# A change to a kernel

A Trainium2 kernel in Tile. Each change is traced through the code before it is run; then its result is given, and at the end why.

## The kernel

This version passes the check below.

~~~python
from contextlib import ExitStack
from itertools import chain
import numpy as np
import concourse.bass as bass
import concourse.tile as tile
from concourse import mybir
from concourse._compat import with_exitstack
from concourse.masks import make_identity
F32 = mybir.dt.float32
F32R = mybir.dt.float32r
AF = mybir.ActivationFunctionType
ALU = mybir.AluOpType
AX = mybir.AxisListType
P = 128
S = 1024
NT = S // P
DQ = 512
NQ = DQ // P
DC = 384
NC_ = DC // P
H = 16
HD0 = 64
INNER = H * HD0
NPAIR = INNER // P
HD1 = 32
NGRP = DQ // P
EPS = 1e-5
EPS_L2 = 1e-12
QB = 256
BUFS = {"stk": 5, "qst": 4, "e4": 8, "wo": 2, "os": 1, "hT": 4, "w": 2, "w3": 3, "raw": 1, "f0": 1, "f1": 2, "p4": 4, "in": 2}
R0, R1 = (0.5, 0), 1.3
SCALE1 = float(np.sqrt(np.float32(HD1)))
@with_exitstack
def xattn_kernel(ctx: ExitStack, tc: tile.TileContext, a: dict, out: bass.AP):
    nc = tc.nc
    x, c = a["x"], a["ctx_768"]
    B = x.shape[0]
    const = ctx.enter_context(tc.tile_pool(name="const", bufs=1))
    sb = ctx.enter_context(tc.tile_pool(name="sb", bufs=2))
    dram = ctx.enter_context(tc.tile_pool(name="dram", bufs=1, space=bass.MemoryType.DRAM))
    psum = ctx.enter_context(tc.tile_pool(name="psum", bufs=2, space=bass.MemoryType.PSUM))
    halves = []
    def bank(name, tag):
        if tag == "s":
            if not halves:
                two = psum.tile([P, 2, 512], F32, tag=tag, name=name)
                halves.extend((two[:, 1, :], two[:, 0, :]))
            return halves.pop()
        return psum.tile([P, 512], F32, tag=tag, bufs={"pe": 3, "acc": 1}[tag], name=name)
    def pair_(name, tag, dt=F32):
        return sb.tile([P, 2, 512], dt, tag=tag, bufs=BUFS[tag], name=name)
    def one(name, tag):
        return sb.tile([P, 512], F32, tag=tag, bufs=BUFS[tag], name=name)
    ident = const.tile([P, P], F32, name="ident")
    make_identity(nc, ident)
    ones = const.tile([P, HD0], F32, name="ones")
    nc.gpsimd.memset(ones, 1.0)
    nhalf = const.tile([P, 16], F32, name="nhalf")
    nc.gpsimd.memset(nhalf, -0.5)
    cols = const.tile([P, 3, NQ], F32, name="cols")
    for i, n in enumerate(("gamma", "beta", "norm_w")):
        nc.scalar.dma_start(cols[:, i, :], a[n])
    bo = const.tile([P, DQ], F32, name="bo")
    nc.scalar.dma_start(bo, a["bo"].partition_broadcast(P))
    cos = const.tile([P, NT, HD1], F32, name="cos")
    nc.scalar.dma_start(cos, a["cos"])
    sin = const.tile([P, NT, HD1], F32, name="sin")
    nc.scalar.dma_start(sin, a["sin"])
    def move(o, i):
        nc.sync.dma_start(o.bitcast(F32), i.bitcast(F32))
    def rsqrt(o, v):
        nc.gpsimd.tensor_tensor(o, v, nhalf[:, : v.shape[1]], ALU.pow)
    def split(hi, lo, src):
        nc.scalar.copy(hi, src)
        nc.vector.tensor_sub(lo, src, hi)
    kept = {}
    def weight(b, name, i, tag, j=0):
        key = f"{name}_{i}_{j}"
        w = pair_(f"w_{key}_{b}", tag, F32R)
        if key not in kept:
            raw = one(f"raw_{key}", "raw")
            if name in ("Wq", "Wk"):
                n = NQ if name == "Wq" else NC_
                src = a[name][:, i * P : (i + 1) * P].rearrange("(n p) m -> p n m", p=P)
                nc.sync.dma_start(raw[:, : n * P].rearrange("p (n m) -> p n m", n=n), src)
            else:
                n = 4
                nc.sync.dma_start(raw, a[name][i * P : (i + 1) * P, j * 512 : (j + 1) * 512])
            split(w[:, 0, : n * P], w[:, 1, : n * P], raw[:, : n * P])
            kept[key] = dram.tile([P, 2, n * P], F32R, name=f"d_{key}")
            move(kept[key], w[:, :, : n * P])
        else:
            move(w[:, :, : kept[key].shape[2]], kept[key])
        return w
    def product(pp, terms):
        n = len(terms)
        for i, (lh, ll, rh, rl) in enumerate(terms):
            nc.tensor.matmul(pp, lh, rh, start=i == 0, stop=False)
            nc.tensor.matmul(pp, lh, rl, start=False, stop=False)
            nc.tensor.matmul(pp, ll, rh, start=False, stop=i == n - 1)
    def by_columns(w, m, rhs, n):
        s = [slice(k * m, (k + 1) * m) for k in range(n)]
        return [(w[:, 0, s[k]], w[:, 1, s[k]], *rhs[k]) for k in range(n)]
    def rotated(b, t, pp, dst, name, tag, acc):
        hd = HD1 // 2
        def heads(ap):
            return ap.rearrange("p (h d) -> p h d", d=HD1)
        def spread(ap):
            return ap.to_broadcast([P, H, ap.shape[2]])
        c_, s_ = cos[:, t : t + 1, :], sin[:, t : t + 1, :]
        uw = pair_(f"{name}_uw", tag)
        u, w = uw[:, 0, :], uw[:, 1, :]
        nc.vector.tensor_mul(heads(u), heads(pp), spread(c_))
        nc.vector.tensor_mul(heads(w)[:, :, :hd], heads(pp)[:, :, hd:], spread(s_[:, :, :hd]))
        nc.vector.tensor_mul(heads(w)[:, :, hd:], heads(pp)[:, :, :hd], spread(s_[:, :, hd:]))
        nc.gpsimd.tensor_add(u, u, w)
        nc.scalar.activation(w, u, AF.Square)
        ss = sb.tile([P, H], F32, tag="ss", bufs=4, name=f"{name}_s")
        nc.vector.tensor_reduce(ss, heads(w), AX.X, ALU.add)
        sm = sb.tile([P, H], F32, tag="sm", bufs=4, name=f"{name}_m")
        nc.vector.tensor_scalar_max(sm, ss, EPS_L2 * EPS_L2)
        ri = sb.tile([P, H], F32, tag="ri", bufs=4, name=f"{name}_r")
        rsqrt(ri, sm)
        nc.vector.tensor_mul(heads(w), heads(u), ri.unsqueeze(2).to_broadcast([P, H, HD1]))
        def rest():
            pt = bank(f"{name}_t", acc)
            for g in range(NGRP):
                nc.tensor.transpose(pt[:, g * P : (g + 1) * P], w[:, g * P : (g + 1) * P], ident)
            hl = pair_(f"{name}_hl", tag, F32R)
            split(hl[:, 0, :], hl[:, 1, :], pt)
            for i in range(2):
                move(
                    dst[i, :, :, t * P : (t + 1) * P].rearrange("g p s -> p g s"),
                    hl[:, i, :].rearrange("p (g s) -> p g s", g=NGRP),
                )
        return rest
    def norm_T(b, h, layer, xt, tag, hTtag, acc):
        n = f"{layer}_{b}_{h}"
        rs = sb.tile([P, 4], F32, tag=f"rs{layer}", bufs=2, name=f"rs{n}")
        ve = sb.tile([P, 4], F32, tag=f"ve{layer}", bufs=2, name=f"ve{n}")
        mv = sb.tile([P, 4, 2], F32, tag=f"mv{layer}", bufs=2, name=f"mv{n}")
        if layer == 0:
            xh = xt
            for t in range(4):
                st = sb.tile([P, 6], F32, tag="st", bufs=2, name=f"st{n}_{t}")
                nc.vector.bn_stats(st, xt[t])
                nc.vector.bn_aggr(mv[:, t, :], st)
            nc.vector.tensor_scalar(ve, mv[:, :, 1], 1.0, EPS, ALU.mult, ALU.add)
            rsqrt(rs, ve)
            for t in range(4):
                nc.vector.tensor_scalar(xh[t], xt[t], mv[:, t, 0:1], rs[:, t : t + 1], ALU.subtract, ALU.mult)
        else:
            xp = [pair_(f"xh{n}_{t}", tag) for t in range(2)]
            xh = [xp[t // 2][:, t % 2, :] for t in range(4)]
            for t in range(4):
                nc.scalar.activation(xh[t], xt[t], AF.Square, accum_out=mv[:, t, 0:1])
            nc.vector.tensor_scalar(ve, mv[:, :, 0], 1.0 / DQ, EPS, ALU.mult, ALU.add)
            rsqrt(rs, ve)
            for t in range(4):
                nc.vector.tensor_scalar_mul(xh[t], xt[t], rs[:, t : t + 1])
        def rest(res):
            for k in range(NQ):
                pp = bank(f"pth{n}_{k}", acc)
                for t in range(4):
                    nc.tensor.transpose(pp[:, t * P : (t + 1) * P], xh[t][:, k * P : (k + 1) * P], ident)
                hT = pair_(f"hT{n}_{k}", hTtag, F32R)
                full = one(f"hf{n}_{k}", f"f{layer}")
                if layer == 0:
                    nc.vector.tensor_scalar(full, pp, cols[:, 0, k : k + 1], cols[:, 1, k : k + 1], ALU.mult, ALU.add)
                else:
                    nc.vector.tensor_scalar_mul(full, pp, cols[:, 2, k : k + 1])
                split(hT[:, 0, :], hT[:, 1, :], full)
                res.append((hT[:, 0, :], hT[:, 1, :]))
        return rest
    class Given:
        def __init__(g, b):
            g.layer0 = False
            g.q0 = [dram.tile([2, P, S], F32R, name=f"q0_{b}_{p}") for p in range(NPAIR)]
            g.k0 = [dram.tile([2, P, S], F32R, name=f"k0_{b}_{p}") for p in range(NPAIR)]
            g.v0 = dram.tile([P, NT, INNER], F32, name=f"v0_{b}")
            g.k1 = dram.tile([2, NGRP, P, S], F32R, name=f"k1_{b}")
            g.v1 = dram.tile([P, NT, DQ], F32, name=f"v1_{b}")
    def given(b, g):
        def keep(pp, dst, h, name):
            hl = pair_(name, "p4", F32R)
            split(hl[:, 0, :], hl[:, 1, :], pp)
            move(dst[:, :, h * 512 : (h + 1) * 512].rearrange("i p s -> p i s"), hl)
        def load(src, h, width, name):
            tiles = [pair_(f"{name}_{b}_{h}_{t}", "in") for t in range(2)]
            for t in range(2):
                r0 = (4 * h + 2 * t) * P
                nc.sync.dma_start(tiles[t][:, :, :width], src[b, r0 : r0 + 2 * P, :].rearrange("(t p) d -> p t d", p=P))
            return [tiles[t // 2][:, t % 2, :] for t in range(4)]
        ct = []
        raw = [load(c, h, DC, "c") for h in range(2)]
        yield
        for h in range(2):
            hi = sb.tile([P, NC_, 512], F32R, tag="ctx", bufs=4, name=f"ch_{b}_{h}")
            lo = sb.tile([P, NC_, 512], F32R, tag="ctx", bufs=4, name=f"cl_{b}_{h}")
            for k in range(NC_):
                pp = bank(f"ptc_{b}_{h}_{k}", "pe")
                for t in range(4):
                    nc.tensor.transpose(pp[:, t * P : (t + 1) * P], raw[h][t][:, k * P : (k + 1) * P], ident)
                split(hi[:, k, :], lo[:, k, :], pp)
            ct.append([(hi[:, k, :], lo[:, k, :]) for k in range(NC_)])
            yield
        hT = [[], []]
        def norm(h):
            later = norm_T(b, h, 0, load(x, h, DQ, "x0"), None, "hT", "pe")
            yield
            later(hT[h])
            yield
        def K():
            for p in range(NPAIR):
                w = weight(b, "Wk", p, "w")
                for h in range(2):
                    pp = bank(f"pk_{b}_{p}_{h}", "pe")
                    product(pp, by_columns(w, P, ct[h], NC_))
                    keep(pp, g.k0[p], h, f"k0_{b}_{p}_{h}")
                    yield
        def Q(h):
            for p in range(NPAIR):
                w = weight(b, "Wq", p, "w")
                pp = bank(f"pq_{b}_{p}_{h}", "pe")
                product(pp, by_columns(w, P, hT[h], NQ))
                keep(pp, g.q0[p], h, f"q0_{b}_{p}_{h}")
                yield
        def tokens(name, j, finish):
            w = [weight(b, name, k, "w3", j) for k in range(NC_)]
            for t in range(NT):
                pp = bank(f"p{name}_{b}_{j}_{t}", "pe")
                s = slice((t % 4) * P, (t % 4 + 1) * P)
                c_ = ct[t // 4]
                product(pp, [(c_[k][0][:, s], c_[k][1][:, s], w[k][:, 0, :], w[k][:, 1, :]) for k in range(NC_)])
                yield from finish(t, pp)
        def keep_v(dst, name):
            two = [None]
            def finish(t, pp):
                if t % 2 == 0:
                    two[0] = pair_(f"{name}_{t}", "p4")
                nc.any.tensor_copy(two[0][:, t % 2, :], pp)
                if t % 2 == 1:
                    nc.sync.dma_start(dst[:, t - 1 : t + 1, :], two[0])
                yield
            return finish
        def V(j):
            return tokens("Wv", j, keep_v(g.v0[:, :, j * 512 : (j + 1) * 512], f"v0_{b}_{j}"))
        def K1():
            rest = []
            def finish(t, pp):
                rest.append(rotated(b, t, pp, g.k1, f"k1_{b}_{t}", "p4", "pe"))
                yield
                if t:
                    rest[t - 1]()
            yield from tokens("wkv", 0, finish)
            yield
            rest[-1]()
        V1 = tokens("wkv", 1, keep_v(g.v1, f"v1_{b}"))
        n0, n1 = norm(0), norm(1)
        k0 = K()
        run(n0, 1)
        for i in range(16):
            if i == 6:
                run(n0, 1)
                yield
                run(n1, 1)
            run(k0, 1)
            yield
        if b == 0:
            yield from turns(Q(0), V(0))
            run(n1, 1)
            yield from turns(Q(1), V(1))
            g.layer0 = True
            yield from K1()
            yield from V1
        else:
            yield from turns(Q(0), K1())
            yield from V(0)
            run(n1, 1)
            yield from turns(Q(1), chain(V(1), V1))
            g.layer0 = True
    def stack0(src, heads, tok, order, name, tag):
        s = sb.tile([P, len(heads), tok.stop - tok.start], F32R, tag=tag, bufs=BUFS[tag], name=name)
        r = slice(heads[0] * HD0, (heads[-1] + 1) * HD0)
        for i, part in enumerate(order):
            move(s[i * HD0 : (i + 1) * HD0], src[part, r, tok].rearrange("(j d) s -> d j s", d=HD0))
        return s
    def attend0(b, g, xt):
        for t in range(NT):
            xt.append(sb.tile([P, DQ], F32, tag="x", bufs=8, name=f"x_{b}_{t}"))
            nc.sync.dma_start(xt[t], x[b, t * P : (t + 1) * P, :])
            nc.gpsimd.tensor_add(xt[t], xt[t], bo)
        for p in range(NPAIR):
            yield from pair0(b, p, g, xt)
    def pair0(b, p, g, xt):
        n = f"{b}_{p}"
        ks = [stack0(g.k0[p], (j,), slice(0, S), (0, 1), f"ks_{n}_{j}", "stk") for j in range(2)]
        v = sb.tile([P, NT, P], F32, tag="v", bufs=2, name=f"v_{n}")
        nc.sync.dma_start(v, g.v0[:, :, p * P : (p + 1) * P])
        wo = weight(b, "Wo", p, "wo")
        r = [slice(j * HD0, (j + 1) * HD0) for j in range(2)]
        for qb in range(S // QB):
            if qb % 2 == 0:
                tok = slice(qb * QB, (qb + 2) * QB)
                qs = [stack0(g.q0[p], (0, 1), tok, (o, 1 - o), f"q{o}_{n}_{qb}", "qst") for o in range(2)]
            eT = [
                [sb.tile([P, 4, QB], F32, tag="e4", bufs=BUFS["e4"], name=f"eT_{n}_{qb}_{j}_{g_}") for g_ in range(2)]
                for j in range(2)
            ]
            rT = None
            for i in range(QB // P):
                q0 = (qb % 2) * QB + i * P
                rb = sb.tile([P, P], F32, tag="rb", bufs=2, name=f"rb_{n}_{qb}_{i}")
                li = sb.tile([P, 2], F32, tag="li", bufs=4, name=f"li_{n}_{qb}_{i}")
                for j in range(2):
                    sc = psum.tile([P, S], F32, tag="s", name=f"s0_{n}_{qb}_{i}_{j}")
                    for o in range(2):
                        for kb in range(2):
                            nc.tensor.matmul(
                                sc[:, kb * 512 : (kb + 1) * 512],
                                qs[o][:, j, q0 : q0 + P],
                                ks[j][:, 0, kb * 512 : (kb + 1) * 512],
                                start=o == 0,
                                stop=o == 1,
                            )
                    m = sb.tile([P, 1], F32, tag="m", bufs=4, name=f"m_{n}_{qb}_{i}_{j}")
                    nc.vector.tensor_reduce(m, sc, AX.X, ALU.max, negate=True)
                    e = sb.tile([P, S], F32, tag="e4", bufs=BUFS["e4"], name=f"e0_{n}_{qb}_{i}_{j}")
                    l = sb.tile([P, 1], F32, tag="l", bufs=4, name=f"l_{n}_{qb}_{i}_{j}")
                    nc.scalar.activation(e, sc, AF.Exp, bias=m, accum_out=l)
                    nc.vector.reciprocal(li[:, j : j + 1], l)
                    nc.gpsimd.tensor_scalar(rb[:, r[j]], ones, li[:, j : j + 1], HD0**-0.5, ALU.mult, ALU.mult)
                    for g_ in range(2):
                        pp = bank(f"pe_{n}_{qb}_{i}_{j}_{g_}", "pe")
                        for k in range(4):
                            nc.tensor.transpose(
                                pp[:, k * P : (k + 1) * P], e[:, (4 * g_ + k) * P : (4 * g_ + k + 1) * P], ident
                            )
                        to = eT[j][g_][:, :, i * P : (i + 1) * P]
                        of = pp.rearrange("p (k q) -> p k q", q=P)
                        if g_ == 0:
                            nc.vector.tensor_copy(to, of)
                        else:
                            nc.scalar.copy(to, of)
                rT = rT if i else bank(f"rT_{n}_{qb}", "pe")
                nc.tensor.transpose(
                    rT[:, i * P : (i + 1) * P], rb, ident
                )
            vals = one(f"vals_{n}_{qb}", "f1")[:, :QB]
            nc.scalar.copy(vals, rT[:, :QB])
            av = bank(f"av_{n}_{qb}", "acc")
            for k in range(NT):
                for j in range(2):
                    nc.tensor.matmul(
                        av[r[j], :QB], v[:, k, r[j]], eT[j][k // 4][:, k % 4, :], start=k == 0, stop=k == NT - 1
                    )
            nc.vector.tensor_mul(vals, av[:, :QB], vals)
            vs = sb.tile([P, 2, QB], F32R, tag="vs", bufs=2, name=f"vs_{n}_{qb}")
            split(vs[:, 0, :], vs[:, 1, :], vals)
            add_projection(vs, wo, xt[qb * 2 : qb * 2 + 2], f"po0_{n}_{qb}")
            yield
    def add_projection(vs, w, xt, name, tag="acc", first=0):
        for i, x_ in enumerate(xt, first):
            pp = bank(f"{name}_{i}", tag)
            s = slice(i * P, (i + 1) * P)
            product(pp, [(vs[:, 0, s], vs[:, 1, s], w[:, 0, :], w[:, 1, :])])
            nc.vector.tensor_add(x_, x_, pp)
    def turns(*steps):
        steps = list(steps)
        while steps:
            for s in list(steps):
                if next(s, "end") == "end":
                    steps.remove(s)
                else:
                    yield
    def query1(b, xt, qd):
        w = [weight(b, "wq", k, "e4") for k in range(NQ)]
        rest = []
        for h in range(2):
            hT = []
            later = norm_T(b, h, 1, xt[4 * h : 4 * h + 4], "qst", "e4", "s")
            yield
            later(hT)
            yield
            for t in range(4):
                pp = bank(f"pq1_{b}_{h}_{t}", "s")
                s = slice(t * P, (t + 1) * P)
                product(pp, [(hT[k][0][:, s], hT[k][1][:, s], w[k][:, 0, :], w[k][:, 1, :]) for k in range(NQ)])
                rest.append(rotated(b, 4 * h + t, pp, qd, f"q1_{b}_{h}_{t}", "qst", "s"))
                yield
                if len(rest) > 1:
                    rest.pop(0)()
        yield
        rest.pop(0)()
    def stack1(src, g, heads, tok, is_k, name, tag):
        s = sb.tile([P, len(heads), tok.stop - tok.start], F32R, tag=tag, bufs=BUFS[tag], name=name)
        r = slice(heads[0] * HD1, (heads[-1] + 1) * HD1)
        for i in range(4):
            part = i // 2 if is_k else i % 2
            move(s[i * HD1 : (i + 1) * HD1], src[part, g, r, tok].rearrange("(j d) s -> d j s", d=HD1))
        return s
    def attend1(b, qd, kd, vd, xt):
        last = None
        for g in range(NGRP):
            n = f"{b}_{g}"
            ks = [stack1(kd, g, (j,), slice(0, S), True, f"k1s_{n}_{j}", "stk") for j in range(4)]
            v = sb.tile([P, NT, P], F32, tag="v", bufs=2, name=f"v1_{n}")
            nc.sync.dma_start(v, vd[:, :, g * P : (g + 1) * P])
            wo = weight(b, "wout", g, "wo")
            for qb in range(2):
                tok = slice(qb * 512, (qb + 1) * 512)
                qs = [stack1(qd, g, (2 * u, 2 * u + 1), tok, False, f"q1s_{n}_{qb}_{u}", "qst") for u in range(2)]
                av = bank(f"av1_{n}_{qb}", "acc")
                es = [pair_(f"es_{n}_{qb}_{u}", "e4") for u in range(2)]
                for k in range(NT):
                    for u in range(2):
                        e = es[u] if k == 0 else pair_(f"e1_{n}_{qb}_{k}_{u}", "e4")
                        sc = psum.tile([P, 2, 512], F32, tag="s", name=f"s1_{n}_{qb}_{k}_{u}")
                        for j in range(2):
                            kj = ks[2 * u + j][:, 0, k * P : (k + 1) * P]
                            nc.tensor.matmul(sc[:, j, :], kj, qs[u][:, j, :], start=True, stop=True)
                        nc.scalar.activation(e, sc, AF.Exp, scale=SCALE1)
                        for j in range(2):
                            r = slice((2 * u + j) * HD1, (2 * u + j + 1) * HD1)
                            nc.tensor.matmul(av[r, :], v[:, k, r], e[:, j, :], start=k == 0, stop=k == NT - 1)
                        if k:
                            nc.vector.tensor_add(es[u], es[u], e)
                    if last and next(last, "end") == "end":
                        last = None
                    yield
                last = finish1(n, qb, es, av, wo, xt)
        for _ in last:
            yield
        for t in range(NT):
            nc.sync.dma_start(out[b, t * P : (t + 1) * P, :], xt[t])
    def finish1(n, qb, es, av, wo, xt):
        o = one(f"o_{n}_{qb}", "f1")
        nc.scalar.copy(o, av)
        yield
        sums = bank(f"l1_{n}_{qb}", "pe")
        for j in range(4):
            nc.tensor.matmul(
                sums[j * HD1 : (j + 1) * HD1, :], ones[:, :HD1], es[j // 2][:, j % 2, :], start=True, stop=True
            )
        rc = one(f"rc_{n}_{qb}", "f1")
        nc.vector.reciprocal(rc, sums)
        nc.vector.tensor_mul(o, o, rc)
        vs = pair_(f"os_{n}_{qb}", "os", F32R)
        split(vs[:, 0, :], vs[:, 1, :], o)
        yield
        yield
        for i in range(2):
            add_projection(vs, wo, xt[qb * 4 + 2 * i : qb * 4 + 2 * i + 2], f"po1_{n}_{qb}", "pe", 2 * i)
            yield
    def run(steps, n):
        for _ in range(n):
            next(steps, None)
    def layer1(b, g, xt):
        qd = dram.tile([2, NGRP, P, S], F32R, name=f"q1_{b}")
        yield from query1(b, xt, qd)
        yield from attend1(b, qd, g.k1, g.v1, xt)
    def both(main, side, ratio):
        due = 0.0
        for _ in main:
            due += ratio
            while due >= 1:
                due -= 1
                next(side, None)
    batches = [Given(b) for b in range(B)]
    todo = [given(b, g) for b, g in enumerate(batches)]
    while not batches[0].layer0:
        next(todo[0])
    for b, g in enumerate(batches):
        xt = []
        nxt = todo[b + 1] if b + 1 < B else iter(())
        both(attend0(b, g, xt), chain(todo[b], nxt), R0[b > 0])
        for _ in todo[b]:
            pass
        both(layer1(b, g, xt), nxt, R1)
def _rope_tables():
    inv_freq = 1.0 / 10000.0 ** (np.arange(0, HD1, 2, dtype=np.float32) / HD1)
    freqs = np.einsum("i,j->ij", np.arange(S, dtype=np.float32), inv_freq)
    emb = np.concatenate([freqs, freqs], axis=-1)
    cos, sin = np.cos(emb).astype(np.float32), np.sin(emb).astype(np.float32)
    sin[:, : HD1 // 2] *= -1
    return [np.ascontiguousarray(v.reshape(NT, P, HD1).transpose(1, 0, 2)) for v in (cos, sin)]
def kernel(**inputs):
    import concourse.bacc as bacc
    from concourse.bass_utils import run_bass_kernel_spmd as run
    def by_feature(v):
        return np.ascontiguousarray(np.asarray(v).reshape(NQ, P).T)
    L0, L1 = "L0_xattn_", "L1_xattn_"
    given = {n: np.ascontiguousarray(inputs[n]) for n in ("x", "ctx_768")}
    given |= {n: np.ascontiguousarray(inputs[L0 + n]) for n in ("Wq", "Wk", "Wv", "Wo", "bo")}
    given |= {n: by_feature(inputs[L0 + n]) for n in ("gamma", "beta")}
    given |= {n: np.ascontiguousarray(inputs[L1 + n]) for n in ("wq", "wkv", "wout")}
    given["norm_w"] = by_feature(inputs[L1 + "norm_w"])
    given["cos"], given["sin"] = _rope_tables()
    nc = bacc.Bacc("TRN2", target_bir_lowering=False, num_devices=1)
    arrays = {f"in_{n}_dram": v for n, v in given.items()}
    aps = {n: nc.dram_tensor(f"in_{n}_dram", v.shape, F32, kind="ExternalInput").ap() for n, v in given.items()}
    out = nc.dram_tensor("out_0_dram", given["x"].shape, F32, kind="ExternalOutput").ap()
    with tile.TileContext(nc, schedule_with_timeline_sim=True) as tc:
        xattn_kernel(tc, aps, out)
    r = run(nc, [arrays], core_ids=[0])
    return r.results[0]["out_0_dram"]
~~~

## The check

Each version is built for the chip and then run in the instruction-level simulator with its race detector on. The run must end, and the outputs must be finite and agree with the reference within bounds. A version can fail by a data race, a semaphore race, a deadlock, NaN or inf, wrong values, a read of memory that it has not written, or a refusal by the build. The simulator fills memory that was never written with NaN and refuses most reads of bytes that still belong to an earlier tile. Tile gives a tile its slot at its first write; tiles of one tag take their slots in the order in which the code first writes them, while other ready work may be reordered; a deadlock over slots is found when the kernel is built.

## Change 1, to the kernel above

~~~diff
--- before.py
+++ after.py
@@ -1,4 +1,5 @@
 from contextlib import ExitStack
+from functools import partial
 from itertools import chain
 import numpy as np
 import concourse.bass as bass
@@ -28,7 +29,7 @@
 EPS_L2 = 1e-12
 QB = 256
 BUFS = {"stk": 5, "qst": 4, "e4": 8, "wo": 2, "os": 1, "hT": 4, "w": 2, "w3": 3, "raw": 1, "f0": 1, "f1": 2, "p4": 4, "in": 2}
-R0, R1 = (0.5, 0), 1.3
+R0, R1 = (0.12, 0), 0.7
 SCALE1 = float(np.sqrt(np.float32(HD1)))
 @with_exitstack
 def xattn_kernel(ctx: ExitStack, tc: tile.TileContext, a: dict, out: bass.AP):
@@ -92,6 +93,9 @@
         else:
             move(w[:, :, : kept[key].shape[2]], kept[key])
         return w
+    def together(first, last):
+        why = mybir.DependencyInfo(mybir.DependencyClass.Sync, mybir.DependencyReason.DATA)
+        tc.add_manual_dep(first.ins, last.ins.name, why, reason="column tiles side by side")
     def product(pp, terms):
         n = len(terms)
         for i, (lh, ll, rh, rl) in enumerate(terms):
@@ -290,16 +294,23 @@
             xt.append(sb.tile([P, DQ], F32, tag="x", bufs=8, name=f"x_{b}_{t}"))
             nc.sync.dma_start(xt[t], x[b, t * P : (t + 1) * P, :])
             nc.gpsimd.tensor_add(xt[t], xt[t], bo)
+        left = Left()
         for p in range(NPAIR):
-            yield from pair0(b, p, g, xt)
-    def pair0(b, p, g, xt):
+            yield from pair0(b, p, g, xt, left)
+        left.tile()
+        for _ in chain(left.block, left.next):
+            yield
+    class Left:
+        tile = staticmethod(lambda: None)
+        block = next = iter(())
+    def pair0(b, p, g, xt, left):
         n = f"{b}_{p}"
         ks = [stack0(g.k0[p], (j,), slice(0, S), (0, 1), f"ks_{n}_{j}", "stk") for j in range(2)]
         v = sb.tile([P, NT, P], F32, tag="v", bufs=2, name=f"v_{n}")
         nc.sync.dma_start(v, g.v0[:, :, p * P : (p + 1) * P])
         wo = weight(b, "Wo", p, "wo")
-        r = [slice(j * HD0, (j + 1) * HD0) for j in range(2)]
         for qb in range(S // QB):
+            after = left.next
             if qb % 2 == 0:
                 tok = slice(qb * QB, (qb + 2) * QB)
                 qs = [stack0(g.q0[p], (0, 1), tok, (o, 1 - o), f"q{o}_{n}_{qb}", "qst") for o in range(2)]
@@ -307,58 +318,63 @@
                 [sb.tile([P, 4, QB], F32, tag="e4", bufs=BUFS["e4"], name=f"eT_{n}_{qb}_{j}_{g_}") for g_ in range(2)]
                 for j in range(2)
             ]
-            rT = None
-            for i in range(QB // P):
-                q0 = (qb % 2) * QB + i * P
-                rb = sb.tile([P, P], F32, tag="rb", bufs=2, name=f"rb_{n}_{qb}_{i}")
-                li = sb.tile([P, 2], F32, tag="li", bufs=4, name=f"li_{n}_{qb}_{i}")
-                for j in range(2):
-                    sc = psum.tile([P, S], F32, tag="s", name=f"s0_{n}_{qb}_{i}_{j}")
-                    for o in range(2):
-                        for kb in range(2):
-                            nc.tensor.matmul(
-                                sc[:, kb * 512 : (kb + 1) * 512],
-                                qs[o][:, j, q0 : q0 + P],
-                                ks[j][:, 0, kb * 512 : (kb + 1) * 512],
-                                start=o == 0,
-                                stop=o == 1,
-                            )
-                    m = sb.tile([P, 1], F32, tag="m", bufs=4, name=f"m_{n}_{qb}_{i}_{j}")
-                    nc.vector.tensor_reduce(m, sc, AX.X, ALU.max, negate=True)
-                    e = sb.tile([P, S], F32, tag="e4", bufs=BUFS["e4"], name=f"e0_{n}_{qb}_{i}_{j}")
-                    l = sb.tile([P, 1], F32, tag="l", bufs=4, name=f"l_{n}_{qb}_{i}_{j}")
-                    nc.scalar.activation(e, sc, AF.Exp, bias=m, accum_out=l)
-                    nc.vector.reciprocal(li[:, j : j + 1], l)
-                    nc.gpsimd.tensor_scalar(rb[:, r[j]], ones, li[:, j : j + 1], HD0**-0.5, ALU.mult, ALU.mult)
-                    for g_ in range(2):
-                        pp = bank(f"pe_{n}_{qb}_{i}_{j}_{g_}", "pe")
-                        for k in range(4):
-                            nc.tensor.transpose(
-                                pp[:, k * P : (k + 1) * P], e[:, (4 * g_ + k) * P : (4 * g_ + k + 1) * P], ident
-                            )
-                        to = eT[j][g_][:, :, i * P : (i + 1) * P]
-                        of = pp.rearrange("p (k q) -> p k q", q=P)
-                        if g_ == 0:
-                            nc.vector.tensor_copy(to, of)
-                        else:
-                            nc.scalar.copy(to, of)
-                rT = rT if i else bank(f"rT_{n}_{qb}", "pe")
-                nc.tensor.transpose(
-                    rT[:, i * P : (i + 1) * P], rb, ident
-                )
-            vals = one(f"vals_{n}_{qb}", "f1")[:, :QB]
-            nc.scalar.copy(vals, rT[:, :QB])
-            av = bank(f"av_{n}_{qb}", "acc")
-            for k in range(NT):
-                for j in range(2):
-                    nc.tensor.matmul(
-                        av[r[j], :QB], v[:, k, r[j]], eT[j][k // 4][:, k % 4, :], start=k == 0, stop=k == NT - 1
-                    )
-            nc.vector.tensor_mul(vals, av[:, :QB], vals)
-            vs = sb.tile([P, 2, QB], F32R, tag="vs", bufs=2, name=f"vs_{n}_{qb}")
-            split(vs[:, 0, :], vs[:, 1, :], vals)
-            add_projection(vs, wo, xt[qb * 2 : qb * 2 + 2], f"po0_{n}_{qb}")
-            yield
+            ready = {}
+            rb = [sb.tile([P, P], F32, tag="rb", bufs=4, name=f"rb_{n}_{qb}_{i}") for i in range(2)]
+            for j in range(2):
+                for i in range(QB // P):
+                    m_ = f"{n}_{qb}_{i}_{j}"
+                    q0 = (qb % 2) * QB + i * P
+                    e = exponentials(m_, [qs[o][:, j, q0 : q0 + P] for o in range(2)], ks[j][:, 0, :], rb[i][:, R0_[j]])
+                    left.tile()
+                    next(left.block, None)
+                    left.tile = partial(transposed, m_, e, eT[j], slice(i * P, (i + 1) * P), ready)
+                    if (j, i) == (0, 0):
+                        left.block = after
+                    yield
+            left.next = finish0(f"{n}_{qb}", rb, v, eT, ready, wo, xt[qb * 2 : qb * 2 + 2])
+    R0_ = [slice(j * HD0, (j + 1) * HD0) for j in range(2)]
+    def exponentials(n, q, k, rb):
+        sc = psum.tile([P, S], F32, tag="s", name=f"s0_{n}")
+        for o in range(2):
+            for kb in range(2):
+                s = slice(kb * 512, (kb + 1) * 512)
+                nc.tensor.matmul(sc[:, s], q[o], k[:, s], start=o == 0, stop=o == 1)
+        m = sb.tile([P, 1], F32, tag="m", bufs=4, name=f"m_{n}")
+        nc.vector.tensor_reduce(m, sc, AX.X, ALU.max, negate=True)
+        e = sb.tile([P, S], F32, tag="e4", bufs=BUFS["e4"], name=f"e0_{n}")
+        l = sb.tile([P, 1], F32, tag="l", bufs=4, name=f"l_{n}")
+        nc.scalar.activation(e, sc, AF.Exp, bias=m, accum_out=l)
+        li = sb.tile([P, 1], F32, tag="li", bufs=4, name=f"li_{n}")
+        nc.vector.reciprocal(li, l)
+        nc.gpsimd.tensor_scalar(rb, ones, li, HD0**-0.5, ALU.mult, ALU.mult)
+        return e
+    def transposed(n, e, eT, s, ready):
+        for g_ in range(2):
+            pp = bank(f"pe_{n}_{g_}", "pe")
+            for k in range(4):
+                nc.tensor.transpose(pp[:, k * P : (k + 1) * P], e[:, (4 * g_ + k) * P : (4 * g_ + k + 1) * P], ident)
+            to = eT[g_][:, :, s]
+            of = pp.rearrange("p (k q) -> p k q", q=P)
+            ready[g_] = nc.scalar.copy(to, of) if g_ else nc.vector.tensor_copy(to, of)
+    def finish0(n, rb, v, eT, ready, wo, xt):
+        rT = bank(f"rT_{n}", "pe")
+        for i in range(2):
+            nc.tensor.transpose(rT[:, i * P : (i + 1) * P], rb[i], ident)
+        vals = one(f"vals_{n}", "f1")[:, :QB]
+        nc.scalar.copy(vals, rT[:, :QB])
+        av = bank(f"av_{n}", "acc")
+        for k in range(NT):
+            for j in range(2):
+                e = eT[j][k // 4][:, k % 4, :]
+                mm = nc.tensor.matmul(av[R0_[j], :QB], v[:, k, R0_[j]], e, start=k == 0, stop=k == NT - 1)
+                if j == 0:
+                    together(mm, ready[k // 4])
+        nc.vector.tensor_mul(vals, av[:, :QB], vals)
+        vs = sb.tile([P, 2, QB], F32R, tag="vs", bufs=1, name=f"vs_{n}")
+        split(vs[:, 0, :], vs[:, 1, :], vals)
+        yield
+        add_projection(vs, wo, xt, f"po0_{n}")
+        yield
     def add_projection(vs, w, xt, name, tag="acc", first=0):
         for i, x_ in enumerate(xt, first):
             pp = bank(f"{name}_{i}", tag)
@@ -413,18 +429,24 @@
                 av = bank(f"av1_{n}_{qb}", "acc")
                 es = [pair_(f"es_{n}_{qb}_{u}", "e4") for u in range(2)]
                 for k in range(NT):
+                    es_k = []
                     for u in range(2):
                         e = es[u] if k == 0 else pair_(f"e1_{n}_{qb}_{k}_{u}", "e4")
+                        es_k.append(e)
                         sc = psum.tile([P, 2, 512], F32, tag="s", name=f"s1_{n}_{qb}_{k}_{u}")
                         for j in range(2):
                             kj = ks[2 * u + j][:, 0, k * P : (k + 1) * P]
                             nc.tensor.matmul(sc[:, j, :], kj, qs[u][:, j, :], start=True, stop=True)
-                        nc.scalar.activation(e, sc, AF.Exp, scale=SCALE1)
-                        for j in range(2):
-                            r = slice((2 * u + j) * HD1, (2 * u + j + 1) * HD1)
-                            nc.tensor.matmul(av[r, :], v[:, k, r], e[:, j, :], start=k == 0, stop=k == NT - 1)
+                        ready = nc.scalar.activation(e, sc, AF.Exp, scale=SCALE1)
+                    for j in range(4):
+                        r = slice(j * HD1, (j + 1) * HD1)
+                        e = es_k[j // 2][:, j % 2, :]
+                        mm = nc.tensor.matmul(av[r, :], v[:, k, r], e, start=k == 0, stop=k == NT - 1)
+                        if j == 0:
+                            together(mm, ready)
+                    for u in range(2):
                         if k:
-                            nc.vector.tensor_add(es[u], es[u], e)
+                            nc.vector.tensor_add(es[u], es[u], es_k[u])
                     if last and next(last, "end") == "end":
                         last = None
                     yield
~~~

### Trace

1. Hunks in order.
 - Import: `partial`.
 - Constants: `R0, R1` go from `(0.5, 0), 1.3` to `(0.12, 0), 0.7`, the number of `given` steps run per main step.
 - `together`: a Sync edge through `add_manual_dep`.
 - `attend0`: a `Left` object carries a pending transpose and pending finish between blocks, drained at the end.
 - `pair0`: loops j then i, four yields per block; tags `s`, `e4`, `rb` (bufs 4), `li` [P,1], and `pe`, `acc`, `f1`, `vs` (bufs 1).
 - `exponentials`, `transposed`, `finish0`: the old body split up.
 - `attend1`: the four `av` matmuls come after both Exp activations, then the additions.

2. Deferred finish. Can `finish0` read an `eT` or `ready` not yet filled? At block q+1, trip (0,0): `exponentials`, then `left.tile()` runs block q's (j=1,i=1) transpose, then `next(left.block, None)` meets an exhausted or empty iterator, then `left.block = after`. Trip (0,1): the new exponentials, the tile for (0,0), then the first half of `finish0` for block q. All four transposes of q are traced by then, and `ready[0]`, `ready[1]` hold the last copies. Trip (1,0) runs the projection; trip (1,1) ends the generator. The final drain calls `left.tile()` and then runs `left.next` through two yields. Sound.

3. `e4`, 8 slots of 4096 bytes. Trip (0,0): four old `eT`, the old e(1,1), and e(0,0), six live. e(1,1) leaves after its transpose. Trip (0,1): four old `eT`, e(0,0), e(0,1), then the first writes of new `eT[0][0]` and `eT[0][1]`: exactly 8. The old `eT` go after the `av` matmuls, which need no further `e4` slot. By trip (1,0) only new `eT[0][0..1]`, e(0,1), e(1,0) are live. No cycle.

4. Other tags. `rb`: two old and two new live before `finish0` reads the old, 4 of 4. `vs`: written in the first half, read in the projection, and the next write is a block later. `v` and `wo`: pair p's tiles are read in pair p+1's first block while p+1's are already loaded, 2 of 2; p-1's ended in pair p's first block. `acc`: `av` is consumed before `po0` is written. Banks: `s` 2×2, `pe` 3, `acc` 1, total 8. SBUF: `rb` adds 1024 bytes, `vs` drops 2048.

5. Does `together` point backwards? The call is `add_manual_dep(first.ins, last.ins.name, ...)` with the matmul as `from_inst`. The description of `issue_after` adds an edge "to" the earlier instruction "from" each later one, so from is the waiter. The copy or Exp is traced before the matmul and does not depend on it: no cycle. Both classes of column tile write disjoint partition quadrants of `av`; the Trainium skill says bits are cleared per bank and quadrant, so `start=k == 0` on each slice leaves the others intact.

6. `attend1`: `es_k` holds e for u=0 and 1. At k≥1, `es[0..1]` and two e tiles are live, with further slots for the next trip; `e4` has 8. The additions follow the matmuls and only write `es[u]`; at k=0 there is no addition. For k=0 the matmul reads `es[u]`, and the addition at k=1 overwrites it after that tracked read. `sc` uses two `s` slots. This closes.

7. New ratios. Does the side work still finish before its reader? `attend0(b=0)` yields 8·4·4 = 128, plus 2 from the drain, 130. 130·0.12 = 15.6, so 15 side calls. `todo[0]` has K1's 9 yields plus V1's 8, one already used by the `while`, 16 left. The chain never reaches `todo[1]`; `for _ in todo[b]: pass` completes batch 0. Before the change, 32·0.5 = 16 calls, the same picture.

8. `layer1(b=0)` yields: `query1` 2·(2+4)+1 = 13; `attend1` 4·2·8 = 64; the last `finish1` 5. Total 82. With `R1 = 0.7`: 57.4, so 57 calls on `todo[1]`. With 1.3 it was 106.

9. Yields of `given(1)`: 1 after the loads; 2 for the ctx halves (3); 16 for K plus 1 extra at i == 6 (20); `turns(Q(0), K1())` 8+9 = 17 (37); `V(0)` 8 (45); `turns(Q(1), chain(V(1), V1))` 8+16 = 24 (69). `g.layer0 = True` needs call 70. At 57 calls, 12 of the last 24 are done: `Q(1)` for p = 0..5 and `V(1)` for t = 0..5. Missing are `Q(1)` p = 6, 7, `V(1)` t = 6, 7, and all of `V1`.

10. Is the rest run before `attend0(1)` reads? The driver goes straight to `both(attend0(b, g, xt), chain(todo[b], nxt), R0[b > 0])`, with `R0[1] = 0`, so `due` stays 0 and no side step runs. The `while not ...layer0` guard names `batches[0]` only. `for _ in todo[b]` comes after `attend0`. So `pair0(1, 4, ...)` executes `nc.sync.dma_start(v, g.v0[:, :, p * P : (p + 1) * P])` over all 8 token tiles, of which t = 6, 7 in columns 512..1023 have no traced writer. Pairs 6 and 7 then read `g.q0[p]` for tokens 512..1023, also unwritten. Tile orders accesses by trace order, so the later writes come after these reads; no dependency makes the load wait for them.

11. The value of B is not printed, but `R0[b > 0]` and `todo[b + 1]` serve at least two batches; with B = 1 the fault would not arise. The pipelining itself closes, its tightest point being `e4` at 8 of 8. The ratio fault is met on every schedule: `v0_1` is read where never written, and the resulting NaN would come downstream of that read. The forecast is an unwritten read, with NaN as the neighbouring label.

Verdict before the run: it reads memory that it has not written, or goes out of bounds (chance of passing: 6 in 100).

### Result

The version produced NaN or inf.

~~~text
NonfiniteError: v0_1_120 has 32768 nan elements, 25%
~~~

## Trying a fix

Step 10 found it. `v0_1_120` is batch 1's `v0_1`; one load of it covers 128 × 8 × 128 elements, and missing token tiles 6 and 7 give 32768, 25%. Every batch needs `layer0` before `attend0`; a guard repairs this at any ratio, keeping `R1 = 0.7`.

~~~diff
--- before.py
+++ after.py
@@ -491,7 +491,7 @@
     batches = [Given(b) for b in range(B)]
     todo = [given(b, g) for b, g in enumerate(batches)]
-    while not batches[0].layer0:
-        next(todo[0])
     for b, g in enumerate(batches):
+        while not g.layer0:
+            next(todo[b], None)
         xt = []
         nxt = todo[b + 1] if b + 1 < B else iter(())
~~~

Batch 0 is traced exactly as before. For batch 1 the guard makes calls 58 to 70, so the remaining `Q(1)`, `V(1)` and `V1` writes precede every read. The default `None` absorbs the generator's end at call 70. No buffer count changes, and `layer1(0)` holds no slot open then. The remaining risk is a numeric or race fault in batch 1 hidden by the NaN; batch 0's use of the same pipeline makes that less likely. Chance of passing: 88 in 100.

The patched version passed the check.

The pass confirms that finishing batch 1's preparation before `attend0(1)` cures the fault; the patched version was not run on a chip. `R1 = 0.7` and the new block pipeline stay, but no run tested their hunks one by one. The guard adds no wait of its own. It gives up interleaving in the trace: calls 58 to 70 come together after `layer1(0)`. The sentence "Every batch needs `layer0` before `attend0`" is stricter than the reads demand. In batch 1 the flag is set only after `V1`, while the last write that `attend0(1)` reads, tiles 6 and 7 of `V(1)`, is traced by call 61. The remaining `V1` writes are read only in `layer1(1)`, and `for _ in todo[b]: pass` would trace them before it.

## Why change 1 failed

The code gives the rule: the producer must be traced before its reader, since a later write cannot feed an earlier read. In the passing kernel no guard protected batch 1; the ratio did, as 82·1.3 allowed 106 calls, while call 61 traces the last write that `attend0(1)` reads and call 70 sets `layer0`. A chip would be harmed too, as the load would take whatever bytes the DRAM tile held (not run).

The trace in hindsight. The trace's forecast was right in cause, and steps 8 to 10 decided it; their counts hold. Step 11 is false in "the resulting NaN would come downstream of that read": the message names the source of the load itself. Its open doubt about B is settled, since batch 1 exists.

Step 5's "from is the waiter" was an inference. The patched version keeps these edges and passes, so no build-time cycle arose, but the edge's direction is not shown. The second read that step 10 names, `g.q0[p]` of pairs 6 and 7 for tokens 512..1023, is not in the message; the patched version's per-batch guard removes it too.

To carry over. When a change alters interleaving ratios or yield counts, count the calls the side generator receives before its first reader, for every batch, and check whether a guard completes the producer if the count falls short.
